# Layernorm, causal multi-head attention and a rank-routed feed-forward layer

A Trainium2 kernel in raw Bass, and a series of changes to it. Each change is traced through the code, then its result is given.

The attention phase walks the NB rows of x with `Fori` and a separate last body, ten slots per body, while the next row is loaded, normalised, transposed and projected inside the current one. Each fp32 operand of the projections is split into an F32R high part and a low remainder (`xTh`/`xTl`, `wh`/`wl`), and PE adds three products per block into PSUM. The scalar engine makes high parts and exponentials, the vector engine low parts, masks and maxima, Pool the layernorm scaling, softmax normalisation and half of the x split, and the sync queue moves tiles and values. Ordering between engines is by counting semaphores with per-row thresholds such as `x_raw`, `x_hi_act`, `t_lo` and `k_full`; a few start-up memsets of `hold` give some counts their first value. The output phase then reads the stored values back and applies the output projection, routing and feed-forward part.

## The inputs

The reference program's inputs, by name, type and shape:

~~~text
L0_attn_x: float32 [8, 512, 1024]
L0_attn_w_qkv: float32 [1536, 1024]
L0_attn_b_qkv: float32 [1536]
L0_attn_w_o: float32 [1024, 512]
L0_attn_b_o: float32 [1024]
L0_ffn_W: float32 [1024, 1024]
L0_ffn_b: float32 [1024]
L0_ffn_A: float32 [64, 1024]
L0_ffn_B: float32 [1024, 64]
L0_ffn_gate_w: float32 [4, 1024]
L0_ffn_gate_b: float32 [4]
~~~

## The kernel

This version passes the check below. Parts that the changes do not touch are left out, as marked.

~~~python
from contextlib import ExitStack
import concourse.bass as bass
from concourse import mybir
ALU = mybir.AluOpType
ACT = mybir.ActivationFunctionType
AX = mybir.AxisListType
F32 = mybir.dt.float32
F32R = mybir.dt.float32r
U32 = mybir.dt.uint32
P = 128
EPS = 1e-5
MASKED = -10000.0
class OutputWeights:
    def __init__(self, nc, ctx, NB, S, D, PART, R, NAG):
        def sb(name, shape, dt, c=ctx):
            return c.enter_context(nc.sbuf_tensor(name, shape, dt))
        KD, KV = D // P, PART // P
        self.R, self.KV = R, KV
        self.SPLIT_EARLY = 7
        with ExitStack() as early:
            wag_raw = sb("wag_raw", [P, KD, NAG], F32, early)
            wo_raw = sb("wo_raw", [P, KV, D], F32, early)
# ... lines 23 to 50 left out
def attention_phase(nc, x, wqkvT, bqk, bv, valsT, wl_late, vals_stored, ps_o, W, woT, bo, wagT, BT):
    NB, S, D = x.shape
    E = wqkvT.shape[1]
    PART = E // 3
    HD = 64
    NH = PART // HD
    NPAIR = NH // 2
    KD = D // P
    NT = S // P
    assert NT == 4 and NH == 8 and S == 512
    PT_OFF = [0, 512, 896, 1152]
    PT_N = 1280
    PT_GROUP = [(0, 512), (512, 512), (1024, 256)]
    PT_BLOCKS = [(i, j, PT_OFF[j] + (i - j) * P) for j in range(NT) for i in range(j, NT)]
    S_OFF = {3: 0, 2: 512, 0: 896, 1: 1024}
    WHOLE, FIRST, SECOND = range(KD), range(KD // 2), range(KD // 2, KD)
    BETWEEN = [
# ... lines 68 to 74 left out
        ([("q", 0, 1, SECOND)], [("k", 1, 1, FIRST)]),
        ([("k", 1, 1, SECOND)], [("q", 1, 1, FIRST)]),
        ([("q", 1, 1, SECOND)], []),
    ]
    BETWEEN_LAST = BETWEEN[:2] + [([(kind, p, 0, FIRST)], [(kind, p, 0, SECOND)])
                                  for kind, p in (("k", 2), ("q", 2), ("k", 3), ("q", 3))] + 4 * [([], [])]
    TURNED = {2: [(0, 0), None, (0, 1)], 3: [(1, 0), (1, 1), (2, 0)], 4: [(2, 1), (3, 0), (3, 1)]}
    X_SLOT = 5
    BARE = 6
    AHEAD = (1, 2, 3, 6, 7)
    BEHIND = 4
    SOON = (0, 1, 5)
    SLOTS = len(BETWEEN)
    KEPT = KD - 2
    with ExitStack() as ctx:
        def sb(name, shape, dt, c=ctx):
            return c.enter_context(nc.sbuf_tensor(name, shape, dt))
        def sem(name):
            return ctx.enter_context(nc.semaphore(name))
        wh = sb("wh", [P, KD, E], F32R)
        wl = sb("wl", [P, KD, 2 * PART], F32R)
# ... lines 96 to 98 left out
        wl_v_late = sb("wl_v_late", [P, KD - KEPT, PART], F32R)
        xTh = sb("xTh", [P, KD, S], F32R)
        xTl = sb("xTl", [P, KD, S], F32R)
        xs = sb("xs", [P, 3, D], F32)
# ... lines 103 to 105 left out
        RAW = 5
        with ExitStack() as early:
            raw = sb("raw", [P, RAW, 2 * PART], F32, early)
        v = sb("v", [P, NT, NH, 2 * HD], F32R)
        PTh = sb("PTh", [P, PT_N], F32R)
        PTl = sb("PTl", [P, PT_N], F32R)
        WT = sb("WT", [P, 3 * P], F32R)
# ... lines 113 to 120 left out
        bqk_s = sb("bqk_s", [P, 2 * NPAIR], F32)
        bv_s = sb("bv_s", [HD, NH], F32)
        stats = sb("stats", [P, 2, 12], F32)
        mv = sb("mv", [P, 2, 2], F32)
        var_eps = sb("var_eps", [P, 2], F32)
        rstd = sb("rstd", [P, 2], F32)
        nmean = sb("nmean", [P, 2], F32)
        mhalf = sb("mhalf", [P, 1], F32)
        mone = sb("mone", [P, 1], F32)
        eps = sb("eps", [P, 1], F32)
        hold = sb("hold", [1, 8], F32)
        nm = sb("nm", [P, 2, 4], F32)
        acc = sb("acc", [P, 2, 4], F32)
        wm = sb("wm", [P, 2, 4], F32)
        cw = sb("cw", [P, 2, 4], F32)
        den = sb("den", [P, 2, 4], F32)
        rden = sb("rden", [P, 2, 4], F32)
        wn = sb("wn", [P, 2, 4], F32)
        ps_s = ctx.enter_context(nc.psum_tensor("ps_s", [P, 3 * 512], F32))
        ps_j = [ps_o[:, i, :] for i in range(2)]
        ps_t = [ctx.enter_context(nc.psum_tensor(f"ps_t{i}", [P, 512], F32)) for i in range(2)]
        ps_v = ctx.enter_context(nc.psum_tensor("ps_v", [P, 512], F32))
# ... lines 143 to 202 left out
        LOADS = {5: range(0, 4), 6: range(4, 8), 7: range(8, 11), 8: range(11, 13)}
        SPLITS = {6: range(0, 2), 7: range(2, 4)}
        POOL_SPLITS = range(4, W.SPLIT_EARLY)
        xf = x.rearrange("b s d -> (b s) d")
        vf = valsT.rearrange("b c t -> (b c) t")
        W_CHUNKS = [[k] for k in range(KD)] + [[k, k + 1] for k in range(0, KD, 2)]
        def wh_chunk(n):
            ks = W_CHUNKS[n]
            return wh[:, ks[0], 0:2 * PART] if len(ks) == 1 else wh[:, ks[0]:ks[0] + 2, 2 * PART:3 * PART]
        def wl_chunk(n):
            ks = W_CHUNKS[n]
            if len(ks) == 1:
                return wl[:, ks[0], :]
            return wl_v[:, ks[0]:ks[0] + 2, :] if ks[0] < KEPT else wl_v_late[:, :, :]
        def wl_values(k):
            return wl_v[:, k, :] if k < KEPT else wl_v_late[:, k - KEPT, :]
        def raw_chunk(n):
            return raw[:, n % RAW, :] if n < KD else raw[:, n % RAW, :].rearrange("p (k c) -> p k c", k=2)
        def x_half(t, b, g):
            cols = slice(g * PART, (g + 1) * PART)
            if t < 3:
                return xs[:, t, cols]
            return x3[:, g, :]
        def x_tile(t, b):
            if t < 3:
                return xs[:, t, :].rearrange("p (g c) -> p g c", g=2)
            return x3[:, :, :]
        def x_turned(t, b, g):
            return x_half(t, b, g).rearrange("p (k t) -> p k t", k=4)
        def x_place(xT, t, g):
            return xT[:, 4 * g:4 * g + 4, t * P:(t + 1) * P]
        def x0_bank(t, g):
            return (ps_t if t % 2 else ps_j)[g]
        X_BANK = {(0, 0): 1, (0, 1): 1, (1, 0): 0, (1, 1): 0, (2, 0): 0, (2, 1): 1, (3, 0): 1, (3, 1): 1}
        def k_bank(p, b):
            return ps_t[0] if p == 1 and isinstance(b, int) and b == 0 else ps_j[0]
        def turned(h, place, last):
            half = None if last else TURNED.get(h, [None] * 3)[place]
            return [] if half is None else [half]
        def between(h, part, b, last):
            return [(kind, p, b + ahead, ks) for kind, p, ahead, ks in (BETWEEN_LAST if last else BETWEEN)[h][part]]
        block = ctx.enter_context(nc.Block())
        @block.sync
        def _(sp):
            def load_x(t, b):
                sp.dma_start(x_tile(t, b), xf[bass.ds(b * S + t * P, P), :].rearrange("p (g c) -> p g c", g=2))\
                    .then_inc(x_landed[t], 16)
# ... lines 250 to 256 left out
            def load_next(n):
                what, k, raw_place, _, _ = W.chunks[n]
                if what == "B":
                    for half in range(2):
                        sp.dma_start(raw_place[half * W.R:(half + 1) * W.R, :], BT[:, :]).then_inc(next_landed[n], 16)
                else:
                    source = woT if what == "wo" else wagT
                    sp.dma_start(raw_place, source[k * P:(k + 1) * P, :]).then_inc(next_landed[n], 16)
            def body(b, last):
                if not last:
                    sp.wait_ge(k_full, 4 * b + 1)
                    for t in range(3):
                        load_x(t, b + 1)
                for h in range(SLOTS):
                    if h == 2 and not last:
                        sp.wait_ge(v_full, 4 * b + 4)
                        load_x(3, b + 1)
                    if h in (3, 5):
                        dup_k((h + 1) // 2, b)
                    if h in (7, 9) and not last:
                        dup_k((h - 7) // 2, b + 1)
                    if h >= 2:
                        store_vals(h - 2, b)
                    if h == 6 and not last:
                        sp.wait_ge(x_lo_pool, 4 * b + 8)
                        sp.dma_start(wl_v_late[:, :, :].bitcast(F32), wl_late[:, :, :]).then_inc(wl_back, 16)
                    if last and h == 5:
                        sp.wait_ge(q_full, 4 * b + 4)
                        for t in range(2):
                            sp.dma_start(W.vraw[:, t, :, :], vals_tile(valsT, 0, t)).then_inc(v_first_landed, 16)
                    if last and h in LOADS:
                        for n in LOADS[h]:
                            load_next(n)
                    if last and h == 7:
                        sp.dma_start(W.bo_s[:, :], bo.partition_broadcast(P)).then_inc(tiles_landed, 16)
                        sp.dma_start(W.xs[:, 0, :], xf[0:P, :]).then_inc(tiles_landed, 16)
# ... lines 293 to 321 left out
        def _(pool):
            def layernorm(t, b):
                n, q = 4 * b + t, t % 2
                pool.wait_ge(mv_ready, n + 1)
                pool.tensor_tensor(var_eps[:, q:q + 1], mv[:, q, 1:2], eps[:, :], ALU.add).then_inc(ve_done, 1)
                pool.tensor_tensor(nmean[:, q:q + 1], mv[:, q, 0:1], mone[:, :], ALU.mult)
                pool.wait_ge(ve_done, n + 1)
                pool.tensor_tensor(rstd[:, q:q + 1], var_eps[:, q:q + 1], mhalf[:, :], ALU.pow)
                pool.drain()
                at = x_tile(t, b)
                pool.tensor_scalar(at, at, nmean[:, q:q + 1], rstd[:, q:q + 1], ALU.add, ALU.mult)\
                    .then_inc(xn_ready, 1)
            def normalise(h, b):
                H, q = 8 * b + h, h % 2
                pool.wait_ge(exp_done, H + 1)
                pool.tensor_tensor(cw[:, q, :], wm[:, q, :], cnt[:, :], ALU.mult).then_inc(cw_done, 1)
                pool.wait_ge(cw_done, H + 1)
                pool.tensor_tensor(den[:, q, :], cw[:, q, :], acc[:, q, :], ALU.add).then_inc(den_ready, 1)
                pool.wait_ge(rden_ready, H + 1)
                pool.tensor_tensor(wn[:, q, :], wm[:, q, :], rden[:, q, :], ALU.mult).then_inc(wn_done, 1)
                for i in range(NT):
                    at = pr[:, q, S_OFF[i]:S_OFF[i] + (i + 1) * P]
                    last = pool.tensor_scalar(at, at, rden[:, q, i:i + 1], 1.0, ALU.mult, ALU.mult)
                last.then_inc(p_ready, 1)
                pool.wait_ge(wn_done, H + 1)
                if h > 0:
                    pool.wait_ge(wt_ready, H)
                pool.tensor_tensor(Dw[:, :].rearrange("p (i t) -> p i t", i=3),
                                   ident[:, :].unsqueeze(1).to_broadcast([P, 3, P]),
                                   wn[:, q, 0:3].unsqueeze(2).to_broadcast([P, 3, P]), ALU.mult).then_inc(d_ready, 1)
            def split_x(g, b):
                if g == 0:
                    pool.wait_ge(x_read, b)
                else:
                    pool.wait_ge(q_full, 4 * b)
                for t in (2, 3):
                    n = 4 * b + 2 * g + t - 5
                    pool.wait_ge(x_raw, 8 * b - 7 + 2 * t + g)
                    pool.tensor_tensor(hold[:, 2 + 2 * g + t:3 + 2 * g + t], mone[0:1, :], mone[0:1, :], ALU.mult)
                    pool.tensor_scalar(x_place(xTh, t, g), x_turned(t, b, g), 1.0, 1.0, ALU.mult, ALU.mult)\
                        .then_inc(x_hi_pool, 1)
                    pool.wait_ge(x_hi_pool, n)
                    pool.tensor_tensor(x_place(xTl, t, g), x_turned(t, b, g), x_place(xTh, t, g).bitcast(F32),
                                       ALU.subtract).then_inc(x_lo_pool, 1)
            def body(b, last):
                for h in range(NH):
                    if h == X_SLOT and not last:
                        split_x(0, b + 1)
                        split_x(1, b + 1)
                    normalise(h, b)
                    if h < 4 and not last:
                        layernorm(h, b + 1)
            pool.memset(ident[:, :], 0.0).then_inc(consts, 1)
            pool.memset(maskf[:, :], 0.0).then_inc(consts, 1)
            pool.memset(mhalf[:, :], -0.5).then_inc(consts, 1)
            pool.memset(mone[:, :], -1.0).then_inc(consts, 1)
            pool.memset(eps[:, :], EPS).then_inc(consts, 1)
            pool.memset(masked[:, :], MASKED).then_inc(consts, 1)
            for i in range(NT):
                pool.memset(cnt[:, i:i + 1], float(S - (i + 1) * P)).then_inc(consts, 1)
            pool.memset(wm[:, :, :], 0.0).then_inc(consts, 1)
            pool.memset(ones[:, :].bitcast(F32), 1.0).then_inc(consts, 1)
            pool.memset(hold[:, 1:2], 0.0).then_inc(vals_ready, 1)
            pool.memset(hold[:, 2:3], 0.0).then_inc(vals_stored, 16)
            pool.memset(hold[:, 0:1], 0.0).then_inc(held, 1)
            pool.memset(hold[:, 3:4], 0.0).then_inc(x_lo_pool, 4)
            pool.wait_ge(consts, 12)
            pool.affine_select(out=ident[:, :], in_=ident[:, :], compare_op=ALU.not_equal, fill=1.0, base=0,
                               pattern=[[-1, P]], channel_multiplier=1).then_inc(consts, 1)
            pool.affine_select(out=maskf[:, :], in_=maskf[:, :], compare_op=ALU.is_ge, fill=1.0, base=0,
                               pattern=[[-1, P]], channel_multiplier=1).then_inc(consts, 1)
            for t in range(NT):
                layernorm(t, 0)
            with pool.Fori(0, NB - 1) as b:
                body(b, False)
# ... lines 397 to 402 left out
            pool.tensor_tensor(W.var_eps[:, 0:1], W.mv[:, 0, 1:2], eps[:, :], ALU.add)
            pool.drain()
            pool.tensor_tensor(W.rstd[:, 0:1], W.var_eps[:, 0:1], mhalf[:, :], ALU.pow)
            pool.drain()
            pool.tensor_scalar(W.shift[:, 0:1], W.mv[:, 0, 0:1], W.rstd[:, 0:1], -1.0, ALU.mult, ALU.mult)\
                .then_inc(first_scale, 1)
        @block.vector
        def _(dve):
            def layernorm_stats(t, b):
                q = t % 2
                dve.wait_ge(x_landed[t], 16 * (b + 1))
                if not (isinstance(b, int) and 4 * b + t < 2):
                    dve.wait_ge(xn_ready, 4 * b + t - 1)
                for i in range(2):
                    dve.bn_stats(stats[:, q, 6 * i:6 * i + 6], x_half(t, b, i))
                dve.drain()
                dve.bn_aggr(mv[:, q, :], stats[:, q, :]).then_inc(mv_ready, 1)
            def x0_low(t):
                for g in range(2):
                    dve.wait_ge(x0_hi, 2 * t + g + 1)
                    dve.tensor_tensor(x_place(xTl, t, g), x0_bank(t, g)[:, :].rearrange("p (k t) -> p k t", k=4),
                                      x_place(xTh, t, g).bitcast(F32), ALU.subtract).then_inc(x_lo_dve, 1)
            def x_low(g, b):
                for t in range(2):
                    dve.wait_ge(x_hi_act, 4 * b + 2 * g + t - 3)
                    dve.tensor_tensor(x_place(xTl, t, g), x_turned(t, b, g), x_place(xTh, t, g).bitcast(F32),
                                      ALU.subtract).then_inc(x_lo_dve, 1)
            def p_lo(h, g, b):
                o, n = PT_GROUP[g]
                dve.wait_ge(t_hi, 3 * (8 * b + h) + g + 1)
                dve.tensor_tensor(PTl[:, o:o + n], ps_t[g % 2][:, 0:n], PTh[:, o:o + n].bitcast(F32),
                                  ALU.subtract).then_inc(t_lo, 1)
            def q_lo(p, b):
                dve.wait_ge(q_high, 4 * b + p + 1)
                for s in range(2):
                    own, other = (slice(0, HD), slice(HD, P)) if s == 0 else (slice(HD, P), slice(0, HD))
                    last = dve.scalar_tensor_tensor(
                        out=qst[other, p % 2, s, :], in0=ps_j[1][own, :], scalar=bqk_s[own, p:p + 1],
                        in1=qst[own, p % 2, s, :].bitcast(F32), op0=ALU.add, op1=ALU.subtract)
                last.then_inc(q_low, 1)
            def k_lo(p, b):
                dve.wait_ge(k_high, 4 * b + p + 1)
                for s in range(2):
                    own = slice(0, HD) if s == 0 else slice(HD, P)
                    last = dve.scalar_tensor_tensor(
                        out=kst[own, p % 2, s, 1, :], in0=k_bank(p, b)[own, :],
# ... lines 449 to 455 left out
            def scores_max(h, b):
                H, q = 8 * b + h, h % 2
                dve.wait_ge(held, 1 + H)
                dve.wait_ge(s_done, H + 1)
                dve.memset(hold[:, 0:1], 0.0).then_inc(held, 1)
                m = maskf[:, :].bitcast(U32)
                diag = ps_s[:, 384:1536].rearrange("p (i c) -> p i c", c=384)[:, :, 0:P]
                dve.copy_predicated(diag, m.unsqueeze(1).to_broadcast([P, 3, P]),
                                    masked[:, :].unsqueeze(1).to_broadcast([P, 3, P])).then_inc(mask_done, 1)
                dve.copy_predicated(ps_s[:, 896:1024], m, masked[:, :].to_broadcast([P, P])).then_inc(mask_done, 1)
                dve.wait_ge(mask_done, 2 * H + 2)
                for i in range(NT):
                    last = dve.tensor_reduce(nm[:, q, i:i + 1], ps_s[:, S_OFF[i]:S_OFF[i] + (i + 1) * P],
                                             AX.X, ALU.max, negate=True)
                last.then_inc(max_done, 1)
                dve.wait_ge(max_done, H + 1)
                dve.tensor_scalar(nm[:, q, 0:3], nm[:, q, 0:3], -MASKED, None, ALU.min).then_inc(nm_ready, 1)
            def reciprocal(h, b):
                dve.wait_ge(den_ready, 8 * b + h + 1)
                dve.reciprocal(rden[:, h % 2, :], den[:, h % 2, :]).then_inc(rden_ready, 1)
            def vals_sum(h, b):
                H = 8 * b + h
# ... lines 478 to 481 left out
            def next_low(n):
                _, _, raw_place, hi, lo = W.chunks[n]
                dve.wait_ge(next_hi, n + 1)
                dve.tensor_tensor(lo, raw_place, hi.bitcast(F32), ALU.subtract).then_inc(next_lo, 1)
# ... lines 486 to 489 left out
            def first_attention_out():
                dve.wait_ge(tiles_landed, 32)
                for half in range(2):
                    cols = slice(512 * half, 512 * half + 512)
                    dve.wait_ge(first_out, half + 1)
                    dve.tensor_tensor(W.y[:, cols], ps_j[half][:, :], W.bo_s[:, cols], ALU.add)
                    dve.drain()
                    dve.bn_stats(W.stats[:, 0, 6 * half:6 * half + 6], W.y[:, cols])
                dve.drain()
                dve.bn_aggr(W.mv[:, 0, :], W.stats[:, 0, :]).then_inc(first_mv, 1)
            def lows(h, part, b, last):
                for kind, p, row, ks in between(h, part, b, last):
                    if ks is not FIRST:
                        {"q": q_lo, "k": k_lo, "v": v_lo}[kind](p, row)
            def body(b, last):
                for h in range(SLOTS):
                    if h < NH:
                        scores_max(h, b)
                    if h == X_SLOT and not last:
                        x_low(0, b + 1)
                    if h in SOON:
                        lows(h, 0, b, last)
                    if h == X_SLOT and not last:
                        x_low(1, b + 1)
                    if last and h == 9:
                        first_attention_out()
                    if h >= 2:
                        vals_sum(h - 2, b)
                    if 1 <= h <= NH:
                        for g in range(2):
                            p_lo(h - 1, g, b)
                    if h < NH:
                        reciprocal(h, b)
                    if h not in SOON:
                        lows(h, 0, b, last)
                    lows(h, 1, b, last)
                    if 1 <= h <= NH:
                        p_lo(h - 1, 2, b)
                    if last and h == 6:
                        first_vals_low()
                    if last:
                        for n in SPLITS.get(h, ()):
                            next_low(n)
                    if not last:
                        if h < 4:
                            layernorm_stats(h, b + 1)
            def split_w(n):
                dve.wait_ge(w_hi, n + 1)
                dve.tensor_tensor(wl_chunk(n), raw_chunk(n), wh_chunk(n).bitcast(F32), ALU.subtract)\
                    .then_inc(w_ready, 1)
            for t in range(3):
                layernorm_stats(t, 0)
            layernorm_stats(3, 0)
            x0_low(0)
            x0_low(1)
# ... lines 545 to 561 left out
        def _(act):
            def x0_high(t):
                for g in range(2):
                    act.wait_ge(x0_full, 2 * t + g + 1)
                    act.activation(x_place(xTh, t, g), x0_bank(t, g)[:, :].rearrange("p (k t) -> p k t", k=4), ACT.Copy)\
                        .then_inc(x0_hi, 1)
            def x_back(t, g, b):
                act.wait_ge(x_full, 8 * b - 7 + 2 * t + g)
                act.activation(x_half(t, b, g), ps_j[X_BANK[t, g]][:, :], ACT.Copy).then_inc(x_raw, 1)
            def x_high(g, b):
                if g == 0:
                    act.wait_ge(x_read, b)
                else:
                    act.wait_ge(q_full, 4 * b)
                for t in range(2):
                    act.activation(x_place(xTh, t, g), x_turned(t, b, g), ACT.Copy).then_inc(x_hi_act, 1)
            def p_hi(h, g, b):
                o, n = PT_GROUP[g]
                act.wait_ge(t_full[g % 2], 2 * (8 * b + h) + g // 2 + 1)
                act.activation(PTh[:, o:o + n], ps_t[g % 2][:, 0:n], ACT.Copy).then_inc(t_hi, 1)
            def masked_spread(h, b):
                act.wait_ge(t_full[1], 2 * (8 * b + h) + 2)
                act.activation(WT[:, :], ps_t[1][:, 0:3 * P], ACT.Copy).then_inc(wt_ready, 1)
            def q_hi(p, b):
                act.wait_ge(q_full, 4 * b + p + 1)
                for s in range(2):
                    own = slice(0, HD) if s == 0 else slice(HD, P)
                    last = act.activation(qst[own, p % 2, s, :], ps_j[1][own, :], ACT.Identity,
                                          bias=bqk_s[own, p:p + 1])
                last.then_inc(q_high, 1)
            def k_hi(p, b):
                act.wait_ge(k_full, 4 * b + p + 1)
                for s in range(2):
                    own = slice(0, HD) if s == 0 else slice(HD, P)
                    last = act.activation(kst[own, p % 2, s, 0, :], k_bank(p, b)[own, :], ACT.Identity,
                                          bias=bqk_s[own, NPAIR + p:NPAIR + p + 1])
                last.then_inc(k_high, 1)
            def v_hi(t, b):
                act.wait_ge(v_full, 4 * b + t + 1)
                act.activation(v[:, t, :, 0:HD], ps_j[t % 2][:, :].rearrange("p (h c) -> p h c", h=NH), ACT.Copy)\
                    .then_inc(v_high, 1)
            def exps(h, b):
                H, q = 8 * b + h, h % 2
                act.wait_ge(nm_ready, H + 1)
                act.activation(wm[:, q, 0:3], nm[:, q, 0:3], ACT.Exp, bias=masked[:, :])
                for i in range(NT):
                    n = (i + 1) * P
                    last = act.activation(pr[:, q, S_OFF[i]:S_OFF[i] + n], ps_s[:, S_OFF[i]:S_OFF[i] + n], ACT.Exp,
                                          bias=nm[:, q, i:i + 1], accum_out=acc[:, q, i:i + 1])
                last.then_inc(exp_done, 1)
            def vals_lo_part(h, b):
                H = 8 * b + h
                act.wait_ge(pv_done, H + 1)
                act.wait_ge(vals_ready, 1 + H)
                act.activation(vt[HD:P, :], ps_v[HD:P, :], ACT.Copy).then_inc(vlo_done, 1)
            def next_high(n):
                what, _, raw_place, hi, _ = W.chunks[n]
                act.wait_ge(next_landed[n], 32 if what == "B" else 16)
                act.activation(hi, raw_place, ACT.Copy).then_inc(next_hi, 1)
            def first_vals_high():
                act.wait_ge(v_first_landed, 32)
                act.activation(W.vh[:, :, :, :], W.vraw[:, :, :, :], ACT.Copy).then_inc(v_first_hi, 1)
            def highs(h, part, b, last):
                for kind, p, row, ks in between(h, part, b, last):
                    if ks is not FIRST:
                        {"q": q_hi, "k": k_hi, "v": v_hi}[kind](p, row)
            def backs(h, place, b, last):
                for t, g in turned(h, place, last):
                    x_back(t, g, b + 1)
            def body(b, last):
                for h in range(SLOTS):
                    late = h == BEHIND or last and h >= BARE
                    if h == X_SLOT and not last:
                        x_high(0, b + 1)
                    backs(h, 0, b, last)
                    if h < NH and not late:
                        exps(h, b)
                    if h in SOON:
                        highs(h, 0, b, last)
                    if h == X_SLOT and not last:
                        x_high(1, b + 1)
                    if h >= 2:
                        vals_lo_part(h - 2, b)
                    if 1 <= h <= NH:
                        for g in range(2):
                            p_hi(h - 1, g, b)
                    backs(h, 1, b, last)
                    if h < NH and late:
                        exps(h, b)
                    if h not in SOON:
                        highs(h, 0, b, last)
                    backs(h, 2, b, last)
                    highs(h, 1, b, last)
                    if last and h == NH:
                        for n in POOL_SPLITS:
                            next_high(n)
                    if 1 <= h <= NH:
                        p_hi(h - 1, 2, b)
                        masked_spread(h - 1, b)
                    if last and h == 9:
                        act.wait_ge(first_scale, 1)
                        act.activation(W.z[:, :], W.y[:, :], ACT.Identity, scale=W.rstd[:, 0:1], bias=W.shift[:, 0:1])
                    if last and h == 6:
                        first_vals_high()
                    if last:
                        for n in SPLITS.get(h, ()):
                            next_high(n)
            def split_w(n):
                act.wait_ge(w_landed[n % RAW], 16 * (n // RAW + 1))
                act.activation(wh_chunk(n), raw_chunk(n), ACT.Copy).then_inc(w_hi, 1)
# ... lines 672 to 689 left out
        def _(pe):
            def transpose_x0(t):
                at = x_tile(t, 0)
                pe.wait_ge(xn_ready, t + 1)
                for g in range(2):
                    if t >= 2:
                        pe.wait_ge(x_lo_dve, 2 * t + g - 3)
                    for k in range(4):
                        last = pe.transpose(x0_bank(t, g)[:, k * P:(k + 1) * P], x_half(t, 0, g)[:, k * P:(k + 1) * P],
                                            ident[:, :])
                    last.then_inc(x0_full, 1)
            def transpose_x(t, g, b):
                pe.wait_ge(xn_ready, 4 * b + t + 1)
                if (t, g) == (0, 0):
                    pe.wait_ge(v_low, 4 * b)
                elif (t, g) == (1, 0):
                    pe.wait_ge(k_low, 4 * b - 1)
                elif (t, g) == (2, 1):
                    pe.wait_ge(q_low, 4 * b - 1)
                else:
                    pe.wait_ge(x_raw, 8 * b - 8 + 2 * t + g)
                for k in range(4):
                    last = pe.transpose(ps_j[X_BANK[t, g]][:, k * P:(k + 1) * P], x_half(t, b, g)[:, k * P:(k + 1) * P],
                                        ident[:, :])
                last.then_inc(x_full, 1)
            def bank_free(kind, p, b, last):
                if kind == "k":
                    if p == 3 and not last:
                        pe.wait_ge(x_raw, 8 * b + 5)
                    elif p == 2:
                        pe.wait_ge(v_low, 4 * b + 3)
                    else:
                        pe.wait_ge(k_low, 4 * b + p)
                elif p == 2 and not last:
                    pe.wait_ge(x_raw, 8 * b + 2)
                elif p == 2:
                    pe.wait_ge(v_low, 4 * b + 4)
                elif p == 3 and not last:
                    pe.wait_ge(x_raw, 8 * b + 8)
                else:
                    pe.wait_ge(q_low, 4 * b + p)
            def project(kind, p, b, ks, last=False):
# ... lines 732 to 736 left out
                for k in ks:
                    if (kind, p) == ("k", 0) and not first and k in (0, 4):
                        pe.wait_ge(x_lo_dve, 8 + 4 * b - 2 + k // 2)
                        pe.wait_ge(x_lo_pool, 4 + 4 * b - 2 + k // 2)
                    for w, xT in ((wh, xTh), (wh, xTl), (wl, xTh)):
                        done = pe.matmul(ps[:, :], w[:, k, c:c + P], xT[:, k, :],
                                         start=(k == 0 and w is wh and xT is xTh), stop=(k == KD - 1 and w is wl),
                                         skip_group_check=True)
                if KD - 1 in ks:
                    done.then_inc(k_full if kind == "k" else q_full, 1)
                elif (kind, p) == ("q", 3) and not last:
                    done.then_inc(x_read, 1)
            def project_v(t, b):
                if t == 0:
# ... lines 751 to 761 left out
                done.then_inc(v_full, 1)
            def scores(h, b):
                H, p, s = 8 * b + h, h // 2, h % 2
                if h % 2 == 0:
                    pe.wait_ge(q_low, 4 * b + p + 1)
                    pe.wait_ge(k_dup[p % 2], 32 * (2 * b + p // 2 + 1))
                if h > 0:
                    pe.wait_ge(exp_done, H)
                for i in range(NT):
                    for part in range(2):
                        last = pe.matmul(ps_s[:, S_OFF[i]:S_OFF[i] + (i + 1) * P],
                                         qst[:, p % 2, s, i * P:(i + 1) * P],
                                         kst[:, p % 2, s, part, 0:(i + 1) * P],
                                         start=(part == 0), stop=(part == 1), skip_group_check=True)
                last.then_inc(s_done, 1)
            def transpose_p(h, g, b):
                bank, H = g % 2, 8 * b + h
                if g >= 2:
                    pe.wait_ge(t_lo, 3 * H + g - 1)
                elif g == 0 and h > 0:
                    pe.wait_ge(t_lo, 3 * H)
                elif g == 1 and h > 0:
                    pe.wait_ge(wt_ready, H)
                if g == 0:
                    pe.wait_ge(p_ready, H + 1)
                if g == 3:
                    pe.wait_ge(d_ready, H + 1)
                    pe.matmul(ps_t[bank][:, 0:3 * P], ones[:, :], Dw[:, :], start=True, stop=True)\
                        .then_inc(t_full[bank], 1)
                    return
                o, n = PT_GROUP[g]
                for i, j, at in PT_BLOCKS:
                    if o <= at < o + n:
                        last = pe.transpose(ps_t[bank][:, at - o:at - o + P],
                                            pr[:, h % 2, S_OFF[i] + j * P:S_OFF[i] + (j + 1) * P], ident[:, :])
                last.then_inc(t_full[bank], 1)
            def values(h, b):
                H = 8 * b + h
# ... lines 800 to 813 left out
            def first_output(half):
                pe.wait_ge(next_lo, W.KV)
                pe.wait_ge(v_first_lo, 1)
                for k in range(W.KV):
                    for a, w in ((W.vh, W.woh), (W.vh, W.wol), (W.vl, W.woh)):
                        done = pe.matmul(ps_j[half][:, :], a[:, 0, k, :], w[:, k, 512 * half:512 * half + 512],
                                         start=(k == 0 and a is W.vh and w is W.woh), stop=(k == W.KV - 1 and a is W.vl))
                done.then_inc(first_out, 1)
            def steps(h, part, b, last):
                for kind, p, row, ks in between(h, part, b, last):
                    if kind == "v":
                        project_v(p, row)
                    else:
                        project(kind, p, row, ks, last)
            def turns(h, place, b, last):
                for t, g in turned(h, place, last):
                    transpose_x(t, g, b + 1)
            def body(b, last):
                for h in range(SLOTS):
                    if h < NH and h != BEHIND and (last or h not in AHEAD):
                        scores(h, b)
                    steps(h, 0, b, last)
                    if h == BEHIND:
                        scores(h, b)
                    turns(h, 0, b, last)
                    if last and h == 9:
                        first_output(1)
                    if h >= 2:
                        values(h - 2, b)
                    if 1 <= h <= NH:
                        transpose_p(h - 1, 0, b)
                        transpose_p(h - 1, 1, b)
                    turns(h, 1, b, last)
                    steps(h, 1, b, last)
                    turns(h, 2, b, last)
                    if last and h == 8:
                        first_output(0)
                    if not last and h + 1 in AHEAD:
                        scores(h + 1, b)
                    if 1 <= h <= NH:
                        transpose_p(h - 1, 2, b)
                        transpose_p(h - 1, 3, b)
            pe.wait_ge(consts, 14)
            for t in range(NT):
                transpose_x0(t)
            pe.wait_ge(x_lo_dve, 2 * NT)
            for k in range(KD):
                pe.wait_ge(w_ready, k + 1)
# ... lines 862 to 869 left out
def output_phase(nc, x, valsT, vals_stored, ps_o, W, bf, gb, out):
    NB, S, D = x.shape
    PART = valsT.shape[1]
    R = W.R
    RANKS = (8, 16, 32, 64)
    NG = len(RANKS)
    NAG = W.wagh.shape[2]
    GW = NAG // 3
# ... lines 878 to 880 left out
    BANK_COLS = [(0, GW), (GW, 2 * GW), (2 * GW, D)]
    BANK_ORDER = (2, 0, 1)
    KD = D // P
    KV = PART // P
    H = 512
    with ExitStack() as ctx:
        def sb(name, shape, dt, c=ctx):
            return c.enter_context(nc.sbuf_tensor(name, shape, dt))
        def sem(name):
            return ctx.enter_context(nc.semaphore(name))
# ... lines 891 to 914 left out
        ps_f = ctx.enter_context(nc.psum_tensor("ps_f", [P, 3, 512], F32))
        ps_x = ctx.enter_context(nc.psum_tensor("ps_x", [P, 2, 512], F32))
        ps_u = ctx.enter_context(nc.psum_tensor("ps_u", [P, 512], F32))
# ... lines 918 to 950 left out
            def load_v(b, i):
                sp.dma_start(vraw[:, i % 2, :, :], vals_tile(valsT, b, i)).then_inc(v_landed[i % 2], 16)
            def load_x(b, i):
                sp.dma_start(xs[:, i % 2, :], xf[bass.ds(b * S + i * P, P), :]).then_inc(x_landed[i % 2], 16)
            def body(b, last):
                for i in range(4):
                    if not (last and i + 2 > 3):
                        sp.wait_ge(x1_done, 2 * (4 * b + i) + 4)
                        load_x(b, i + 2)
                    if not (last and i + 3 > 3):
                        sp.wait_ge(v_ready, 4 * b + i + 2)
                        load_v(b, i + 3)
                    sp.wait_ge(out_done, 2 + 2 * (4 * b + i + 1))
                    sp.dma_start(outf[bass.ds(b * S + i * P, P), :], outs[:, i % 2, :]).then_inc(out_stored[i % 2], 16)
# ... lines 965 to 975 left out
        def _(pool):
# ... lines 977 to 1000 left out
            def body(b, last):
                for i in range(4):
                    if not (last and i == 3):
                        layernorm_scale(0, 4 * b + i + 1)
                        first_residual(b, i + 1)
                        layernorm_scale(1, 4 * b + i + 1)
                    layernorm_scale(2, 4 * b + i)
                    second_residual(b, i)
# ... lines 1009 to 1014 left out
            for at, (done, turn) in enumerate(starts):
                pool.memset(hold[:, at:at + 1], 0.0).then_inc(done, turn)
            pool.wait_ge(consts, 4)
            pool.affine_select(out=ident[:, :], in_=ident[:, :], compare_op=ALU.not_equal, fill=1.0, base=0,
# ... lines 1019 to 1086 left out
            def body(b, last):
                for i in range(4):
                    n, more = 4 * b + i, not (last and i == 3)
                    if more:
                        attention_out(n + 1)
                    route(n)
                    if not (last and i + 2 > 3):
                        v_low(b, i + 2)
                    if more:
                        second_layernorm(b, i + 1)
                        x2_low(n + 1)
                    ffn_out(n)
            def split_w(n):
                _, _, raw_place, hi, lo = W.chunks[n]
                dve.wait_ge(w_hi, n - W.SPLIT_EARLY + 1)
                dve.tensor_tensor(lo, raw_place, hi.bitcast(F32), ALU.subtract).then_inc(w_ready, 1)
# ... lines 1103 to 1149 left out
            def body(b, last):
                for i in range(4):
                    n, more = 4 * b + i, not (last and i == 3)
                    if not (last and i + 2 > 3):
                        v_high(b, i + 2)
                    if more:
                        first_norm(n + 1)
                    u_transposed(n)
                    if more:
                        second_norm(b, i + 1)
                        x2_high(n + 1)
                    last_norm(n)
            def split_w(n):
                _, _, raw_place, hi, lo = W.chunks[n]
                act.activation(hi, raw_place, ACT.Copy).then_inc(w_hi, 1)
# ... lines 1165 to 1172 left out
        def _(pe):
# ... lines 1174 to 1216 left out
            def body(b, last):
                for i in range(4):
                    n, more = 4 * b + i, not (last and i == 3)
                    ffn(n)
                    if more:
                        transpose_x2(n + 1)
                    if not (last and i + 2 > 3):
                        attention_product(b, i + 2)
            attention_product(0, 1)
            pe.wait_ge(consts, 5)
            transpose_x2(0)
            pe.wait_ge(w_ready, len(late))
            with pe.Fori(0, NB - 1) as b:
                body(b, False)
            body(NB - 1, True)
def build(nc, valsT, wl_late, out, x, wqkvT, bqk, bv, woT, bo, wagT, bf, gb, BT):
    with ExitStack() as room:
        W = OutputWeights(nc, room, *x.shape, woT.shape[0], BT.shape[0], wagT.shape[1])
    with nc.semaphore("vals_stored") as vals_stored, nc.psum_tensor("ps_o", [P, 2, 512], F32) as ps_o:
        attention_phase(nc, x, wqkvT, bqk, bv, valsT, wl_late, vals_stored, ps_o, W, woT, bo, wagT, BT)
        output_phase(nc, x, valsT, vals_stored, ps_o, W, bf, gb, out)
def kernel(L0_attn_x, L0_attn_w_qkv, L0_attn_b_qkv, L0_attn_w_o, L0_attn_b_o, L0_ffn_W, L0_ffn_b, L0_ffn_A,
# ... lines 1239 to 1259 left out
    aps = {k: nc.dram_tensor(f"in_{k}", a.shape, mybir.dt.from_np(a.dtype), kind="ExternalInput").ap()
           for k, a in arrays.items()}
    valsT = nc.dram_tensor("valsT", (x.shape[0], part, x.shape[1]), F32, kind="Internal").ap()
    wl_late = nc.dram_tensor("wl_late", (P, 2, part), F32, kind="Internal").ap()
    out = nc.dram_tensor("out", x.shape, F32, kind="ExternalOutput").ap()
# ... lines 1265 to 1268 left out
~~~

## The check

Each version is built for the chip and then run in the instruction-level simulator with its race detector on. The run must end, and the outputs must be finite and agree with the reference within bounds. A version can fail by a data race (a PSUM bank conflict among them), a semaphore race, a deadlock, NaN or inf, wrong values, a read of memory that it has not written, or a refusal by the build. The simulator fills memory that was never written with NaN and refuses most reads of bytes that still belong to an earlier tile.

## Change 1, to the kernel above

~~~diff
--- before.py
+++ after.py
@@ -128,7 +128,7 @@
         mhalf = sb("mhalf", [P, 1], F32)
         mone = sb("mone", [P, 1], F32)
         eps = sb("eps", [P, 1], F32)
-        hold = sb("hold", [1, 8], F32)
+        hold = sb("hold", [1, 6], F32)
         nm = sb("nm", [P, 2, 4], F32)
         acc = sb("acc", [P, 2, 4], F32)
         wm = sb("wm", [P, 2, 4], F32)
@@ -350,17 +350,16 @@
                                    ident[:, :].unsqueeze(1).to_broadcast([P, 3, P]),
                                    wn[:, q, 0:3].unsqueeze(2).to_broadcast([P, 3, P]), ALU.mult).then_inc(d_ready, 1)
             def split_x(g, b):
-                if g == 0:
-                    pool.wait_ge(x_read, b)
-                else:
-                    pool.wait_ge(q_full, 4 * b)
                 for t in (2, 3):
-                    n = 4 * b + 2 * g + t - 5
-                    pool.wait_ge(x_raw, 8 * b - 7 + 2 * t + g)
-                    pool.tensor_tensor(hold[:, 2 + 2 * g + t:3 + 2 * g + t], mone[0:1, :], mone[0:1, :], ALU.mult)
-                    pool.tensor_scalar(x_place(xTh, t, g), x_turned(t, b, g), 1.0, 1.0, ALU.mult, ALU.mult)\
-                        .then_inc(x_hi_pool, 1)
-                    pool.wait_ge(x_hi_pool, n)
+                    if g == 0:
+                        pool.wait_ge(x_hi_act, 6 * b + t - 5)
+                    else:
+                        pool.wait_ge(q_full, 4 * b)
+                        pool.wait_ge(x_raw, 8 * b - 6 + 2 * t)
+                        pool.tensor_tensor(hold[:, 2 + t:3 + t], mone[0:1, :], mone[0:1, :], ALU.mult)
+                        pool.tensor_scalar(x_place(xTh, t, g), x_turned(t, b, g), 1.0, 1.0, ALU.mult, ALU.mult)\
+                            .then_inc(x_hi_pool, 1)
+                        pool.wait_ge(x_hi_pool, 2 * b + t - 3)
                     pool.tensor_tensor(x_place(xTl, t, g), x_turned(t, b, g), x_place(xTh, t, g).bitcast(F32),
                                        ALU.subtract).then_inc(x_lo_pool, 1)
             def body(b, last):
@@ -422,9 +421,12 @@
                     dve.wait_ge(x0_hi, 2 * t + g + 1)
                     dve.tensor_tensor(x_place(xTl, t, g), x0_bank(t, g)[:, :].rearrange("p (k t) -> p k t", k=4),
                                       x_place(xTh, t, g).bitcast(F32), ALU.subtract).then_inc(x_lo_dve, 1)
+            def x_back(t, g, b):
+                dve.wait_ge(x_full, 8 * b - 7 + 2 * t + g)
+                dve.tensor_copy(x_half(t, b, g), ps_j[X_BANK[t, g]][:, :]).then_inc(x_raw, 1)
             def x_low(g, b):
                 for t in range(2):
-                    dve.wait_ge(x_hi_act, 4 * b + 2 * g + t - 3)
+                    dve.wait_ge(x_hi_act, 6 * b + 4 * g + t - 5)
                     dve.tensor_tensor(x_place(xTl, t, g), x_turned(t, b, g), x_place(xTh, t, g).bitcast(F32),
                                       ALU.subtract).then_inc(x_lo_dve, 1)
             def p_lo(h, g, b):
@@ -505,12 +507,14 @@
                 for h in range(SLOTS):
                     if h < NH:
                         scores_max(h, b)
+                    if 1 <= h <= 3 and not last:
+                        layernorm_stats(h - 1, b + 1)
                     if h == X_SLOT and not last:
                         x_low(0, b + 1)
                     if h in SOON:
                         lows(h, 0, b, last)
-                    if h == X_SLOT and not last:
-                        x_low(1, b + 1)
+                    if h == 3 and not last:
+                        x_back(1, 1, b + 1)
                     if last and h == 9:
                         first_attention_out()
                     if h >= 2:
@@ -518,6 +522,8 @@
                     if 1 <= h <= NH:
                         for g in range(2):
                             p_lo(h - 1, g, b)
+                    if h == X_SLOT and not last:
+                        x_low(1, b + 1)
                     if h < NH:
                         reciprocal(h, b)
                     if h not in SOON:
@@ -531,8 +537,8 @@
                         for n in SPLITS.get(h, ()):
                             next_low(n)
                     if not last:
-                        if h < 4:
-                            layernorm_stats(h, b + 1)
+                        if h == 3:
+                            layernorm_stats(3, b + 1)
             def split_w(n):
                 dve.wait_ge(w_hi, n + 1)
                 dve.tensor_tensor(wl_chunk(n), raw_chunk(n), wh_chunk(n).bitcast(F32), ALU.subtract)\
@@ -573,7 +579,8 @@
                     act.wait_ge(x_read, b)
                 else:
                     act.wait_ge(q_full, 4 * b)
-                for t in range(2):
+                for t in range(4 if g == 0 else 2):
+                    act.wait_ge(x_raw, 8 * b - 7 + 2 * t + g)
                     act.activation(x_place(xTh, t, g), x_turned(t, b, g), ACT.Copy).then_inc(x_hi_act, 1)
             def p_hi(h, g, b):
                 o, n = PT_GROUP[g]
@@ -645,7 +652,8 @@
                     if 1 <= h <= NH:
                         for g in range(2):
                             p_hi(h - 1, g, b)
-                    backs(h, 1, b, last)
+                    if h != 3:
+                        backs(h, 1, b, last)
                     if h < NH and late:
                         exps(h, b)
                     if h not in SOON:
~~~

The change moves the first-half xTh copies of tiles 2 and 3 from Pool to x_high, moves x_back(1, 1) to the vector engine, reorders its layernorm_stats and x_low calls, and narrows hold. Two things are to be checked: whether x_raw increments from two engines arrive in the order its thresholds assume, and whether the x_hi_act thresholds in x_low and split_x match x_high's six increments per row.

`TURNED` takes the halves in the order (0, 0), (0, 1), (1, 0) and on, so half (t, g) owns count 2t + g + 1 of its row in `x_raw`. Seven copies stay on the scalar engine, a strict FIFO queue by the Trainium skill, "TensorE: Matmul & The Clock Gate"; `if h != 3:` leaves out only (1, 1). In row 1 PE turns (1, 1) after `x_raw` 3 and raises `x_full` to 4, for which the vector engine's `x_back(1, 1, b + 1)` waits. PE turns (2, 0) only after `x_raw` 4, and the copy of (2, 0) waits for `x_full` 5. Increment 4 therefore falls between 3 and 5.

`for t in range(4 if g == 0 else 2):` gives `x_hi_act` four increments, then two. In row 1 `6 * b + 4 * g + t - 5` is 1, 2, 5 and 6, and split_x's `6 * b + t - 5` is 3 and 4 for tiles 2 and 3. Each threshold names its own copy. `x_hi_pool` rises twice per row, as `2 * b + t - 3` counts, and `hold` is written up to column 5 of six.

Verdict: it passes the check.

Result: the version passed the check.

## Change 2, to the kernel above

This one passes the check and is taken as given; some later changes start from it.

~~~diff
--- before.py
+++ after.py
@@ -81,9 +81,6 @@
     TURNED = {2: [(0, 0), None, (0, 1)], 3: [(1, 0), (1, 1), (2, 0)], 4: [(2, 1), (3, 0), (3, 1)]}
     X_SLOT = 5
     BARE = 6
-    AHEAD = (1, 2, 3, 6, 7)
-    BEHIND = 4
-    SOON = (0, 1, 5)
     SLOTS = len(BETWEEN)
     KEPT = KD - 2
     with ExitStack() as ctx:
@@ -264,7 +261,8 @@
                     sp.dma_start(raw_place, source[k * P:(k + 1) * P, :]).then_inc(next_landed[n], 16)
             def body(b, last):
                 if not last:
-                    sp.wait_ge(k_full, 4 * b + 1)
+                    sp.wait_ge(x_lo_dve, 8 + 4 * b)
+                    sp.wait_ge(x_lo_pool, 4 + 4 * b)
                     for t in range(3):
                         load_x(t, b + 1)
                 for h in range(SLOTS):
@@ -507,8 +505,7 @@
                         scores_max(h, b)
                     if h == X_SLOT and not last:
                         x_low(0, b + 1)
-                    if h in SOON:
-                        lows(h, 0, b, last)
+                    lows(h, 0, b, last)
                     if h == X_SLOT and not last:
                         x_low(1, b + 1)
                     if last and h == 9:
@@ -520,8 +517,6 @@
                             p_lo(h - 1, g, b)
                     if h < NH:
                         reciprocal(h, b)
-                    if h not in SOON:
-                        lows(h, 0, b, last)
                     lows(h, 1, b, last)
                     if 1 <= h <= NH:
                         p_lo(h - 1, 2, b)
@@ -630,28 +625,25 @@
                     x_back(t, g, b + 1)
             def body(b, last):
                 for h in range(SLOTS):
-                    late = h == BEHIND or last and h >= BARE
+                    bare = last and h >= BARE
+                    if h < NH and not bare:
+                        exps(h, b)
                     if h == X_SLOT and not last:
                         x_high(0, b + 1)
-                    backs(h, 0, b, last)
-                    if h < NH and not late:
-                        exps(h, b)
-                    if h in SOON:
-                        highs(h, 0, b, last)
+                    highs(h, 0, b, last)
                     if h == X_SLOT and not last:
                         x_high(1, b + 1)
+                    backs(h, 0, b, last)
                     if h >= 2:
                         vals_lo_part(h - 2, b)
                     if 1 <= h <= NH:
                         for g in range(2):
                             p_hi(h - 1, g, b)
                     backs(h, 1, b, last)
-                    if h < NH and late:
+                    if h < NH and bare:
                         exps(h, b)
-                    if h not in SOON:
-                        highs(h, 0, b, last)
+                    highs(h, 1, b, last)
                     backs(h, 2, b, last)
-                    highs(h, 1, b, last)
                     if last and h == NH:
                         for n in POOL_SPLITS:
                             next_high(n)
@@ -830,11 +822,9 @@
                     transpose_x(t, g, b + 1)
             def body(b, last):
                 for h in range(SLOTS):
-                    if h < NH and h != BEHIND and (last or h not in AHEAD):
+                    if h < NH:
                         scores(h, b)
                     steps(h, 0, b, last)
-                    if h == BEHIND:
-                        scores(h, b)
                     turns(h, 0, b, last)
                     if last and h == 9:
                         first_output(1)
@@ -848,8 +838,6 @@
                     turns(h, 2, b, last)
                     if last and h == 8:
                         first_output(0)
-                    if not last and h + 1 in AHEAD:
-                        scores(h + 1, b)
                     if 1 <= h <= NH:
                         transpose_p(h - 1, 2, b)
                         transpose_p(h - 1, 3, b)
~~~

## Change 3, on top of change 2

~~~diff
--- before.py
+++ after.py
@@ -125,7 +125,7 @@
         mhalf = sb("mhalf", [P, 1], F32)
         mone = sb("mone", [P, 1], F32)
         eps = sb("eps", [P, 1], F32)
-        hold = sb("hold", [1, 8], F32)
+        hold = sb("hold", [1, 3], F32)
         nm = sb("nm", [P, 2, 4], F32)
         acc = sb("acc", [P, 2, 4], F32)
         wm = sb("wm", [P, 2, 4], F32)
@@ -355,7 +355,6 @@
                 for t in (2, 3):
                     n = 4 * b + 2 * g + t - 5
                     pool.wait_ge(x_raw, 8 * b - 7 + 2 * t + g)
-                    pool.tensor_tensor(hold[:, 2 + 2 * g + t:3 + 2 * g + t], mone[0:1, :], mone[0:1, :], ALU.mult)
                     pool.tensor_scalar(x_place(xTh, t, g), x_turned(t, b, g), 1.0, 1.0, ALU.mult, ALU.mult)\
                         .then_inc(x_hi_pool, 1)
                     pool.wait_ge(x_hi_pool, n)
@@ -382,7 +381,7 @@
             pool.memset(hold[:, 1:2], 0.0).then_inc(vals_ready, 1)
             pool.memset(hold[:, 2:3], 0.0).then_inc(vals_stored, 16)
             pool.memset(hold[:, 0:1], 0.0).then_inc(held, 1)
-            pool.memset(hold[:, 3:4], 0.0).then_inc(x_lo_pool, 4)
+            pool.memset(hold[:, 0:1], 0.0).then_inc(x_lo_pool, 4)
             pool.wait_ge(consts, 12)
             pool.affine_select(out=ident[:, :], in_=ident[:, :], compare_op=ALU.not_equal, fill=1.0, base=0,
                                pattern=[[-1, P]], channel_multiplier=1).then_inc(consts, 1)
~~~

The change narrows hold to three columns, drops split_x's write to hold, and points the memset that raises x_lo_pool at hold[:, 0:1]. Two things are to be checked: whether both Pool memsets of hold[:, 0:1] are ordered with each other and with the memset in scores_max, and whether split_x's tensor_scalar still reads x_turned only after x_back has written it.

Pool issues `pool.memset(hold[:, 0:1], 0.0).then_inc(held, 1)` and directly after it `pool.memset(hold[:, 0:1], 0.0).then_inc(x_lo_pool, 4)`. Both write column 0, no wait stands between them, and `pool.wait_ge(consts, 12)` comes after both. By the Trainium skill, "GPSIMD Engine Reference", a Pool instruction's completion gates what waits on its semaphore and does not hold back the next Pool instruction. The second write therefore has no synchronisation with the first that the race detector counts. `dve.wait_ge(held, 1 + H)` in scores_max follows the first memset and adds nothing between the two.

In split_x the tensor_scalar follows `pool.wait_ge(x_raw, 8 * b - 7 + 2 * t + g)`, and x_back raises `x_raw` when its copy into the half is complete. That read is ordered.

Both memsets store 0.0 in one element of one partition, so a chip would hold the same bytes in either order. The race detector still meets two unsynchronised writes of `hold`, during start-up and before any row.

Verdict: it fails with a data race.

Result: the version failed with a data race.

~~~text
RaceCondition: Single-core race (core 0)
WRITE(hold) without proper synchronization with prior op WRITE(hold) which is Pool instruction #19, but this WRITE is only synchronized with Pool instructions through #4.
Prior Instruction I-299 :  PL Memset out=[dt.float32@hold_set:[[3, 1], [1, 1]]] mode=Const constant=0  update:S[held]++1
Current Instruction I-300 :  PL Memset out=[dt.float32@hold_set:[[3, 1], [1, 1]]] mode=Const constant=0  update:S[x_lo_pool]+=4
~~~

## Change 4, on top of change 2

~~~diff
--- before.py
+++ after.py
@@ -261,8 +261,7 @@
                     sp.dma_start(raw_place, source[k * P:(k + 1) * P, :]).then_inc(next_landed[n], 16)
             def body(b, last):
                 if not last:
-                    sp.wait_ge(x_lo_dve, 8 + 4 * b)
-                    sp.wait_ge(x_lo_pool, 4 + 4 * b)
+                    sp.wait_ge(k_full, 4 * b + 1)
                     for t in range(3):
                         load_x(t, b + 1)
                 for h in range(SLOTS):
~~~

The change makes the sync queue wait on k_full, rather than on x_lo_dve and x_lo_pool, before it loads three x tiles of the next row. Two things are to be checked: whether k_full at 4 * b + 1 implies that every reader of those xs tiles has finished, and whether k_full reaches that count without depending on the loads queued behind the wait.

`k_full` rises four times per row, and count 4 * b + 1 is project("k", 0, b) finishing k = KD - 1. For rows after the first, that projection passes `pe.wait_ge(x_lo_dve, 8 + 4 * b - 2 + k // 2)` and the `x_lo_pool` wait beside it; at k = 4 they ask for 8 + 4b and 4 + 4b. Those are all four `x_low` and all four `split_x` subtracts of row b, each behind the copy that read the same half. PE's own transposes came before through `x_full` and `x_raw`. For row 0, `pe.wait_ge(x_lo_dve, 2 * NT)` stands in PE's queue first, and split_x starts with row 1. The count covers every reader.

Tiles 0 to 2 of row b were queued at the start of body(b - 1) and tile 3 in its slot 2, ahead of this wait. `bank_free` for k and p = 0 asks for `k_low` at 4 * b, a count of earlier rows. PE turns row b + 1 only from slot 2 of body(b), after `scores(0, b)`, which needs the keys of that projection. So `k_full` reaches 4 * b + 1 without the loads queued behind it.

Verdict: it passes the check.

Result: the version passed the check.

## Change 5, to the kernel above

~~~diff
--- before.py
+++ after.py
@@ -264,7 +264,8 @@
                     sp.dma_start(raw_place, source[k * P:(k + 1) * P, :]).then_inc(next_landed[n], 16)
             def body(b, last):
                 if not last:
-                    sp.wait_ge(k_full, 4 * b + 1)
+                    sp.wait_ge(x_lo_dve, 8 + 4 * b)
+                    sp.wait_ge(x_lo_pool, 4 + 4 * b)
                     for t in range(3):
                         load_x(t, b + 1)
                 for h in range(SLOTS):
~~~

The change replaces the sync queue's k_full wait before the three load_x calls with waits on x_lo_dve and x_lo_pool. Two things are to be checked: whether x_lo_dve at 8 + 4 * b and x_lo_pool at 4 + 4 * b imply that all reads of the old xs tiles are over, and whether both counts, with their starting increments, name row b for every b.

`load_x` for t = 0, 1, 2 overwrites `xs`. In row b tiles 0 and 1 are read last by `x_high`, then by `x_low`, which waits on `x_hi_act` for the same half. Tile 2 is read last by split_x's tensor_scalar, then by its subtract, which waits on `x_hi_pool`. The statistics, Pool's scaling and PE's transposes lie earlier on the chain `mv_ready`, `xn_ready`, `x_full`, `x_raw`. Four `x_low` and four subtracts complete the row, so the two counts together cover all reads.

Row 0 goes through PE, x0_high and x0_low instead, and PE's `pe.wait_ge(x_lo_dve, 2 * NT)` shows its total to be 8. Pool reads no row-0 tile in split_x, and `pool.memset(hold[:, 3:4], 0.0).then_inc(x_lo_pool, 4)` supplies 4. Each later row adds 4 to both. At b = 0 the waits ask for 8 and 4, at b = 1 for 12 and 8, so they name row b every time. Row b's counts rise in slot X_SLOT of body(b - 1) from tiles already loaded, so the sync queue does not wait on itself.

Verdict: it passes the check.

Result: the version passed the check.

## Change 6, to the kernel above

~~~diff
--- before.py
+++ after.py
@@ -573,7 +573,8 @@
                     act.wait_ge(x_read, b)
                 else:
                     act.wait_ge(q_full, 4 * b)
-                for t in range(2):
+                for t in range(4 if g == 0 else 2):
+                    act.wait_ge(x_raw, 8 * b - 7 + 2 * t + g)
                     act.activation(x_place(xTh, t, g), x_turned(t, b, g), ACT.Copy).then_inc(x_hi_act, 1)
             def p_hi(h, g, b):
                 o, n = PT_GROUP[g]
~~~

The change makes x_high(0, b) copy four tiles instead of two into xTh and wait on x_raw before each copy. Two things are to be checked: whether the xTh places of tiles 2 and 3 have no unordered writes between x_high and split_x, and whether the x_hi_act thresholds in x_low still match the number and order of x_high's increments.

`x_place(xTh, t, g)` for t = 2, 3 and g = 0 is written on Pool by split_x(0, b), after `pool.wait_ge(x_read, b)` and the wait on `x_raw`. With `for t in range(4 if g == 0 else 2):` the scalar engine writes the same two places in x_high(0, b), after `act.wait_ge(x_read, b)` and its own wait on `x_raw`. Both sides wait on the same counts from PE and x_back. x_high has no wait on `x_hi_pool`, and split_x has none on `x_hi_act`. For tile 2 of row 1 both are released by `x_read` 1 and `x_raw` 5, and nothing orders one write of xTh against the other.

x_high now adds six to `x_hi_act` per row while `4 * b + 2 * g + t - 3` still counts four. In row 1, x_low(1, 1) asks for 3, which is the copy of tile 2 in the first half and not its own operand. That is a second fault. Its threshold is reached only when the scalar engine's copy of tile 2 has finished, and that copy already takes part in the unordered pair of writes. The double write is met first.

Verdict: it fails with a data race.

Result: the version failed with a data race.

~~~text
RaceCondition: Single-core race (core 0)
WRITE(xTh) without proper synchronization with prior op WRITE(xTh) which is Pool instruction #97, but this WRITE is only synchronized with Pool instructions through #87.
Prior Instruction I-465 :  PL TensorScalarPtr out=[dt.float32r@xTh_set+256:[[4096, 128], [512, 4], [1, 128]]] in=[dt.float32@xs_set+2048:[[3072, 128], [1, 512]], 1, 1] op0=AluOpType.mult reverse0=False op1=AluOpType.mult reverse1=False apply_transpose=False is_tensor_scalar_addr=False is_scalar_tensor_tensor=False is_tensor_tensor_scan=False negate_second_output=False  update:S[x_hi_pool]++1
[cut]
~~~

## Change 7, on top of change 1

~~~diff
--- before.py
+++ after.py
@@ -513,8 +513,8 @@
                         x_low(0, b + 1)
                     if h in SOON:
                         lows(h, 0, b, last)
-                    if h == 3 and not last:
-                        x_back(1, 1, b + 1)
+                    if h == X_SLOT and not last:
+                        x_low(1, b + 1)
                     if last and h == 9:
                         first_attention_out()
                     if h >= 2:
~~~

The change replaces the vector engine's x_back(1, 1, b + 1) call in slot 3 with an x_low(1, b + 1) call in slot X_SLOT, keeping the later x_low call there. Two things are to be checked: whether some engine still copies half (1, 1) back and increments x_raw for it, and whether x_lo_dve rises by the four per row that its waiters assume.

`TURNED[3]` is (1, 0), (1, 1), (2, 0). In the version it starts from, `if h != 3:` on the scalar engine leaves out place 1 of slot 3, and the vector engine's `x_back(1, 1, b + 1)` stands in for it. The diff removes that call. For row 1, in the first trip, PE turns (1, 1) and raises `x_full` to 4, but neither body copies that half, and `x_raw` stays at 3.

PE's next turn is (2, 0), whose `pe.wait_ge(x_raw, 8 * b - 8 + 2 * t + g)` asks for 4. The scalar engine comes to x_back(2, 0) in place 2 of slot 3 and waits for `x_full` at 8 - 7 + 4 = 5, which only PE's turn of (2, 0) raises. PE waits for the fourth `x_raw`, and the scalar engine, whose copy would raise it, waits for the fifth `x_full`. The circle is closed.

In slot X_SLOT x_low(0) and two calls of x_low(1) raise `x_lo_dve` by six per row, where `8 + 4 * b - 2 + k // 2` counts four. That second fault lies in slot 5, which is never reached.

Verdict: it deadlocks.

Result: the version deadlocked.

~~~text
DeadlockException: Deadlock detected!
simulate(): machine quiescent with 19 timeline(s) still parked — deadlock:
  core 0 I-1567: parked on SemWait { wait: SyncWait { sync_type: semaphore, id: 125, ant_name: Some("x_full"), wait_mode: sem_ge_reg, wait_value: None, wait_reg: Some("Activation_tmp_1564") }, receive_overhead_ns: 8 }
  core 0 I-1569: parked on DeviceAcquire { device: Engine { engine: Activation, component: WAIT_STAGE }, role: OTHER, parts: DeviceParts { mask: 65535, mode: 0 } }
  core 0 I-1570: parked on DeviceAcquire { device: Engine { engine: Activation, component: WAIT_STAGE }, role: OTHER, parts: DeviceParts { mask: 65535, mode: 0 } }
  core 0 I-1572: parked on DeviceAcquire { device: Engine { engine: Activation, component: WAIT_STAGE }, role: OTHER, parts: DeviceParts { mask: 65535, mode: 0 } }
[cut]
~~~

## Change 8, on top of change 4

~~~diff
--- before.py
+++ after.py
@@ -125,7 +125,7 @@
         mhalf = sb("mhalf", [P, 1], F32)
         mone = sb("mone", [P, 1], F32)
         eps = sb("eps", [P, 1], F32)
-        hold = sb("hold", [1, 8], F32)
+        hold = sb("hold", [1, 3], F32)
         nm = sb("nm", [P, 2, 4], F32)
         acc = sb("acc", [P, 2, 4], F32)
         wm = sb("wm", [P, 2, 4], F32)
@@ -354,7 +354,7 @@
                 for t in (2, 3):
                     n = 4 * b + 2 * g + t - 5
                     pool.wait_ge(x_raw, 8 * b - 7 + 2 * t + g)
-                    pool.tensor_tensor(hold[:, 2 + 2 * g + t:3 + 2 * g + t], mone[0:1, :], mone[0:1, :], ALU.mult)
+                    pool.drain()
                     pool.tensor_scalar(x_place(xTh, t, g), x_turned(t, b, g), 1.0, 1.0, ALU.mult, ALU.mult)\
                         .then_inc(x_hi_pool, 1)
                     pool.wait_ge(x_hi_pool, n)
@@ -381,7 +381,7 @@
             pool.memset(hold[:, 1:2], 0.0).then_inc(vals_ready, 1)
             pool.memset(hold[:, 2:3], 0.0).then_inc(vals_stored, 16)
             pool.memset(hold[:, 0:1], 0.0).then_inc(held, 1)
-            pool.memset(hold[:, 3:4], 0.0).then_inc(x_lo_pool, 4)
+            pool.memset(hold[:, 0:1], 0.0).then_inc(x_lo_pool, 4)
             pool.wait_ge(consts, 12)
             pool.affine_select(out=ident[:, :], in_=ident[:, :], compare_op=ALU.not_equal, fill=1.0, base=0,
                                pattern=[[-1, P]], channel_multiplier=1).then_inc(consts, 1)
~~~

The change narrows hold to three columns, replaces split_x's write to hold with pool.drain(), and points the memset that raises x_lo_pool at hold[:, 0:1]. Two things are to be checked: whether both Pool memsets of hold[:, 0:1] and the memset in scores_max are ordered, and whether the tensor_scalar after the drain reads x_turned only after x_back's write.

Column 0 of `hold` is now the target of two neighbouring Pool instructions, `pool.memset(hold[:, 0:1], 0.0).then_inc(held, 1)` and `pool.memset(hold[:, 0:1], 0.0).then_inc(x_lo_pool, 4)`. The memsets before them use columns 1 and 2. No wait or drain separates the pair; `pool.wait_ge(consts, 12)` follows it, and `held` is awaited on the vector engine, by `dve.wait_ge(held, 1 + H)` in scores_max. The Trainium skill, "GPSIMD Engine Reference", says that completion holds back only what waits on the instruction's semaphore. The later write has no synchronisation with the earlier one that the race detector counts.

In split_x, `pool.wait_ge(x_raw, 8 * b - 7 + 2 * t + g)` stands ahead of `pool.drain()` and the tensor_scalar, and x_back raises that count when its copy is complete. In row 1 tile 2 asks for 5 and 6. That read is ordered.

On a chip either order leaves 0.0 in the one element, so only the detector's rule is broken. It is broken in Pool's start-up code, before any row, by two unsynchronised writes of `hold`.

Verdict: it fails with a data race.

Result: the version failed with a data race.

~~~text
RaceCondition: Single-core race (core 0)
WRITE(hold) without proper synchronization with prior op WRITE(hold) which is Pool instruction #19, but this WRITE is only synchronized with Pool instructions through #4.
Prior Instruction I-300 :  PL Memset out=[dt.float32@hold_set:[[3, 1], [1, 1]]] mode=Const constant=0  update:S[held]++1
Current Instruction I-301 :  PL Memset out=[dt.float32@hold_set:[[3, 1], [1, 1]]] mode=Const constant=0  update:S[x_lo_pool]+=4
~~~
